# A change to a kernel

A Trainium2 kernel in raw Bass for eight cores. Each change is traced through the code before it is run; then its result is given, and at the end why.

## The inputs

From the reference program:

~~~python
kernel_name = 'mk_conv_seq_d2_conv_nchw64_778ff8'
_drawn_inputs = setup_inputs
def setup_inputs(seed: int = 0):
    np.random.seed(seed)
    _w = jnp.asarray
    def _rec_inputs():
        import jax
        import jax.numpy as jnp
        _gk = jax.random.key(seed)
        x = -0.0009438 + 1 * jax.random.normal(jax.random.fold_in(_gk, 1), (2, 64, 96, 96), jnp.float32)
        return x
    x = _rec_inputs()
    def _L0_conv_setup():
        import jax, jax.numpy as jnp
        import numpy as np
        B, C, IC, H, W = (2, 64, 32, 96, 96)
        key = jax.random.key(seed)
        ks = jax.random.split(key, 8)
        s_in = 1.0 / np.sqrt(C)
        s_ic = 1.0 / np.sqrt(IC)
        return {'x': jax.random.normal(ks[0], (B, C, H, W), dtype=jnp.float32), 'Wg': jax.random.uniform(ks[1], (IC, C), jnp.float32, -s_in, s_in), 'bg': jax.random.uniform(ks[2], (IC,), jnp.float32, -s_in, s_in), 'Wt': jax.random.uniform(ks[3], (IC, C), jnp.float32, -s_in, s_in), 'bt': jax.random.uniform(ks[4], (IC,), jnp.float32, -s_in, s_in), 'Wp': jax.random.uniform(ks[5], (IC, C), jnp.float32, -s_in, s_in), 'bp': jax.random.uniform(ks[6], (IC,), jnp.float32, -s_in, s_in), 'Wo': jax.random.uniform(ks[7], (C, IC), jnp.float32, -s_ic, s_ic), 'bo': jax.random.uniform(jax.random.fold_in(key, 9), (C,), jnp.float32, -s_ic, s_ic)}
    _L0_conv_all = _L0_conv_setup()
    _L0_conv_in = {k: v for k, v in _L0_conv_all.items() if k in ('Wg', 'bg', 'Wt', 'bt', 'Wp', 'bp', 'Wo', 'bo', )}
    del _L0_conv_all
    def _L1_conv_setup():
        import jax, jax.numpy as jnp
        import numpy as np
        key = jax.random.key(seed)
        ks = jax.random.split(key, 7)
        B, C, H, W = (4, 64, 64, 64)
        C8 = C // 8
        return {'x': jax.random.normal(ks[0], (B, C, H, W), dtype=jnp.float32), 'Wq': jax.random.normal(ks[1], (C8, C), dtype=jnp.float32) * 0.05, 'bq': jax.random.normal(ks[2], (C8,), dtype=jnp.float32) * 0.05, 'Wk': jax.random.normal(ks[3], (C8, C), dtype=jnp.float32) * 0.05, 'bk': jax.random.normal(ks[4], (C8,), dtype=jnp.float32) * 0.05, 'Wv': jax.random.normal(ks[5], (C, C), dtype=jnp.float32) * 0.05, 'bv': jax.random.normal(ks[6], (C,), dtype=jnp.float32) * 0.05}
    _L1_conv_all = _L1_conv_setup()
    _L1_conv_in = {k: v for k, v in _L1_conv_all.items() if k in ('Wq', 'bq', 'Wk', 'bk', 'Wv', 'bv', )}
    del _L1_conv_all
    return {
        "x": x,
        "L0_conv_Wg": _L0_conv_in["Wg"],
        "L0_conv_bg": _L0_conv_in["bg"],
        "L0_conv_Wt": _L0_conv_in["Wt"],
        "L0_conv_bt": _L0_conv_in["bt"],
        "L0_conv_Wp": _L0_conv_in["Wp"],
        "L0_conv_bp": _L0_conv_in["bp"],
        "L0_conv_Wo": _L0_conv_in["Wo"],
        "L0_conv_bo": _L0_conv_in["bo"],
        "L1_conv_Wq": _L1_conv_in["Wq"],
        "L1_conv_bq": _L1_conv_in["bq"],
        "L1_conv_Wk": _L1_conv_in["Wk"],
        "L1_conv_bk": _L1_conv_in["bk"],
        "L1_conv_Wv": _L1_conv_in["Wv"],
        "L1_conv_bv": _L1_conv_in["bv"],
    }
def setup_inputs(seed=0):
    import zlib
    import numpy as np
    out = dict(_drawn_inputs(seed))
    spreads = {}
    factors = {'L0_conv_bt': 4.802, 'L0_conv_bp': 8.0, 'L1_conv_bq': 8.0, 'L1_conv_bk': 8.0}
    for name, (base, spread) in spreads.items():
        noise = np.random.default_rng([zlib.crc32(name.encode()), seed]).standard_normal(out[name].shape)
        drawn = base * np.exp(spread * noise) if base else spread * noise
        out[name] = jnp.asarray(drawn.astype(out[name].dtype))
    for name, factor in factors.items():
        out[name] = (out[name] * factor).astype(out[name].dtype)
    return out
~~~

## The kernel

This version passes the check below. Parts that the changes do not touch are left out, as marked.

~~~python
from contextlib import ExitStack
import concourse.bass as bass
from concourse import mybir
F32 = mybir.dt.float32
F32R = mybir.dt.float32r
ALU = mybir.AluOpType
ACT = mybir.ActivationFunctionType
AX = mybir.AxisListType
CORES = 8
C = 64
D = 32
DQ = 8
BANK = 512
K = 128
P3 = 3 * D
W_T, W_P, W_QK = 0, 2 * P3, 4 * P3
W_G = W_QK + 4 * D
W_V = W_G + 2 * D
W_O = W_V + 2 * C
W_BG = W_O + 4 * C
W_BV = W_BG + D
W_BT = W_BV + C
W_BP, W_BQK, W_BO = W_BT + 1, W_BT + 2, W_BT + 3
W_LOW, W_BLOW = W_BT + 4, W_BT + 5
W_COLS = W_BT + 6
def attention_kernel(nc, x, wpack, out):
    H = x.shape[1]
    N = 2 * H
    OWN = out.shape[1]
    T = N // 128
    TH = T // 2
    CH = H // BANK
    assert H % BANK == 0 and N % 128 == 0
    PARTS = CH
    PW = H // PARTS
    AU = -(-H // (2 * BANK))
    AW = [H // (4 * AU) * 2 + 2 * (u < H % (4 * AU) // 4) for u in range(AU)]
    A_AT = [2 * sum(AW[:u]) for u in range(AU)]
    A_UNITS = T * AU
    A_LEAD = 3
    assert 2 * sum(AW) == H and max(AW) <= BANK
    UW = 3 * BANK
    THIRDS = N // (2 * UW)
    QW = UW // 4
    QZ = BANK - QW
    ZE = 4
    P_SLOTS = 4
    TT = T // THIRDS
    B_UNITS = THIRDS * T * 2
    assert THIRDS * 2 * UW == N
    X1 = H // QW
    X_SETS = X1 // 4
    X_SET = H // X_SETS
    VT = 4
    V_JOBS = TH // VT
    CHANGE = [("qk", 0), ("qk", 1), ("qk", 2), ("v", 0), *[("x1", k) for k in range(4, 8)], ("qk", 3), ("v", 1),
              ("x1", 8), ("x1", 9), ("qk", 4), ("x1", 10), ("qk", 5), ("x1", 11), ("qk", 6), ("qk", 7), ("v", 2),
              ("qk", 8), ("qk", 9), ("scores", 0), ("qk", 10), ("qk", 11)]
    QK_BANKS = 3
    V_EARLY = sum(name == "v" for name, _ in CHANGE)
    V_AFTER = {j: V_EARLY + j - 1 for j in range(1, 1 + V_JOBS - V_EARLY)}
    assert X1 == 12 and V_JOBS % V_EARLY == 0
    BLOCKS = N // BANK
    OWN_BLOCKS = OWN // BANK
    EXTRA = OWN - OWN_BLOCKS * BANK
    assert OWN_BLOCKS == 2 and 0 < EXTRA <= 128
    first_a, first_b = list(range(3)), list(range(CH, CH + 3))
    others = [k for k in range(BLOCKS) if k not in first_a + first_b]
    others.sort(key=lambda k: k % CH // (CH // 3))
    CHUNKS = [first_a[:2], first_b[:2], [first_a[2], first_b[2]]] + [others[k:k + 2] for k in range(0, len(others), 2)]
    NJ = len(CHUNKS)
    OWN_CHUNKS = 3
    JW = 2 * BANK
    X_RING = 2
    P_EARLY, P_LATE = 2, 4
    P_RING = P_EARLY + P_LATE
    KEPT = 12
    PIECES = [(k, c) for k in range(OWN_BLOCKS) for c in range(2)]
    PW1 = BANK // 2
    BUFFERS = 3
    GT1 = 4
    GROUPS = [range(t, t + GT1) for t in range(0, T - GT1, GT1)] + [range(T - 4, T - 2), range(T - 2, T - 1), range(T - 1, T)]
    NG = len(GROUPS)
    GROUP_OF = {t: i for i, tiles in enumerate(GROUPS) for t in tiles}
    assert T % GT1 == 0 and KEPT % GT1 == 0
    FLUSHES = [range(t, t + 8) for t in range(0, T - 8, 8)] + [range(T - 8, T - 2), range(T - 2, T)]
    NF = len(FLUSHES)
    FLUSH_OF = {t: i for i, tiles in enumerate(FLUSHES) for t in tiles}
    FLUSH_AFTER = {(tiles.stop + 1, 7 if tiles.stop < T - 2 else 4): i for i, tiles in enumerate(FLUSHES[:-1])}
    FILL_AFTER = {}
    for t in range(T - 1):
        tiles = GROUPS[GROUP_OF[t]]
        late, n = t >= T - 8, t - tiles.start
        for piece in range(len(PIECES)):
            if n == 0:
                at = tiles.stop, 5 + piece
            elif late and len(tiles) == GT1:
                at = tiles.stop + (n + 1) // 2, (0, 0, 4, 0)[n] + piece
            else:
                at = tiles.stop + n, piece if late else 2 * piece
            assert at not in FILL_AFTER
            FILL_AFTER[at] = (t, piece)
    assert list(FILL_AFTER) == sorted(FILL_AFTER)
    SLOTS = []
    for t in range(T):
        for j in range(NJ):
            SLOTS.append(("scores", t, j))
            if (t, j) in FLUSH_AFTER:
                SLOTS.append(("flush", FLUSH_AFTER[t, j], 0))
    SLOTS.append(("flush", NF - 1, 0))
    ctx = ExitStack()
    with ctx:
        def sb(name, shape, dt=F32, stack=ctx):
            return stack.enter_context(nc.sbuf_tensor(name, shape, dt))
        def sem(name):
            return ctx.enter_context(nc.semaphore(name))
        w = sb("w", [128, W_COLS])
        w_half = sb("w_half", [128, 2, P3])
        ident = sb("ident", [128, 128])
        ones = sb("ones", [128, D])
        warm = sb("warm", [128, 128])
        warm_exp = sb("warm_exp", [128, 1])
        x_sb = sb("x_sb", [128, H])
        th = sb("th", [K, N], F32R)
        psd = sb("psd", [K, N], F32R)
        with ExitStack() as l0:
            ph = sb("ph", [K, N], F32R, l0)
            gT = sb("gT", [128, T * D], F32, l0)
            part = sb("part", [128, T, AU], F32, l0)
            negmax = sb("negmax", [128, T], F32, l0)
            nmh = sb("nmh", [128, T], F32R, l0)
            nml = sb("nml", [128, T], F32, l0)
            nmT = sb("nmT", [TT, THIRDS, 2, 128], F32R, l0)
            with ExitStack() as pass_a:
                absd = sb("absd", [128, AU, 2, BANK], F32, pass_a)
                raw = sb("raw", [P3, 2, BANK], F32, pass_a)
            with ExitStack() as pass_b:
                p0 = sb("p0", [128, P_SLOTS, UW], F32, pass_b)
                psum_p = sb("psum_p", [128, 2, 2, 4, QW], F32, pass_b)
                z_sb = sb("z_sb", [128, 2, QW], F32, pass_b)
                yn = sb("yn", [128, 2 * THIRDS, QW], F32, pass_b)
        with ExitStack() as l1:
            vT = sb("vT", [128, T * C], F32, l1)
            p1_early = sb("p1_early", [128, P_EARLY, 2, JW], F32, l1)
            p1_third = sb("p1_third", [128, X_RING, JW], F32, l1)
            p1_extra = sb("p1_extra", [128, KEPT, 2, EXTRA], F32, l1)
            vw = sb("vw", [128, KEPT, OWN_CHUNKS, C], F32, l1)
            negm = sb("negm", [128, 2, GT1, NJ], F32, l1)
            ssum = sb("ssum", [128, 2, GT1, NJ], F32, l1)
            factor = sb("factor", [128, 2, GT1, NJ], F32, l1)
            scaled = sb("scaled", [128, 2, GT1, NJ], F32, l1)
            least = sb("least", [128, 2, GT1], F32, l1)
            tile_sum = sb("tile_sum", [128, 2, GT1], F32, l1)
            inv = sb("inv", [128, 2, GT1], F32, l1)
            weight = sb("weight", [128, GT1, OWN_CHUNKS], F32, l1)
            with ExitStack() as change:
                qk_hi = sb("qk_hi", [128, QK_BANKS, QW], F32R, change)
# ... lines 158 to 160 left out
        ps = ctx.enter_context(nc.psum_tensor("ps", [128, 8, BANK], F32))
# ... lines 162 to 167 left out
        late_hi, late_lo, g_done = sem("late_hi"), sem("late_lo"), sem("g_done")
        nm_done, nm_hi, nm_lo, nm_t, nm_copied = (sem(n) for n in ("nm_done", "nm_hi", "nm_lo", "nm_t", "nm_copied"))
        nm_in = [sem(f"nm_in{k}") for k in range(THIRDS)]
        st_mm, p_exp, p_summed, p_used = sem("st_mm"), sem("p_exp"), sem("p_summed"), sem("p_used")
        y_copied, z_mm, z_copied, z_inv, y_done = (sem(n) for n in ("y_copied", "z_mm", "z_copied", "z_inv", "y_done"))
        wo_mm, x1_done = sem("wo_mm"), sem("x1_done")
# ... lines 174 to 183 left out
        def job_bank(k):
            return (k - len(jobs)) % 8
        GT = 3
        BLOCK_UNITS = BANK // 128 * AU
        AT_UNIT = {}
# ... lines 189 to 192 left out
        for k in range(THIRDS - 1):
            AT_UNIT[AU * TT * (k + 1) + 18] = ("maxima", k)
        free = [BLOCK_UNITS * k + 18 for k in range(BLOCKS) if BLOCK_UNITS * k + 18 not in AT_UNIT]
        for k in range(TH // GT):
            AT_UNIT[free[k]] = ("g", GT * k)
        A_ORDER = [("diff", 0)]
        issued, since = 1, BANK
        for g in range(A_UNITS):
            since = 0 if g in AT_UNIT else since + 1
            lead = min(A_LEAD - 1 if since < 3 else A_LEAD, 1 + g // 2)
            ahead = range(issued, min(g + lead + 1, A_UNITS))
            issued += len(ahead)
            A_ORDER += [("sum", g)] + ([AT_UNIT[g]] if since == 0 else []) + [("diff", k) for k in ahead]
        RING = [item for item in A_ORDER if item[0] != "sum"]
        LATE = [item for item in RING if item[0] in ("theta", "phi")]
        stacks = {"theta": (th, W_T, 1, W_BT), "phi": (ph, W_P, 2, W_BP)}
        def ring_banks(d):
            return ps[:, 4 * (d % 2) + 2:4 * (d % 2) + 4, :]
        def stack_weights(name, k):
            half = k // CH
            return w[:, stacks[name][1] + half * P3:stacks[name][1] + (half + 1) * P3]
        def block_of_x(k):
            return x_sb[:, k % CH * BANK:(k % CH + 1) * BANK]
        def split_target(name, c):
            if name in ("sum", "diff"):
                at = int(name == "diff") * H + c * BANK
                return psd[0:P3, at:at + BANK], 2, W_BP if name == "sum" else None
            dst, _, lo, bias = stacks[name]
            return dst[0:P3, c * BANK:(c + 1) * BANK], lo, bias
        def by_array(g):
            return g % (2 * T) // 2 % ZE == ZE - 1
        def unit(g):
            return ps[:, 3 * (g % 2):3 * (g % 2) + 3, :]
        def v_bank(k):
            return ps[:, 7 if k <= V_EARLY else 6 + (k - V_EARLY - 1) % 2, :]
        def buffer(r):
            return ps[:, 2 * (r % BUFFERS):2 * (r % BUFFERS) + 2, :]
        def count(r, kind):
            return sum(s[0] == kind for s in SLOTS[:r + 1])
        def place(t):
            return GROUP_OF[t] % 2, t - GROUPS[GROUP_OF[t]].start
        def p1(t):
            return p1_early[:, t % P_RING] if t % P_RING < P_EARLY else p1_late[:, t % P_RING - P_EARLY]
        block = ctx.enter_context(nc.Block())
        @block.sync
        def _(sp):
# ... lines 239 to 241 left out
            for third in range(THIRDS):
                if third < THIRDS - 1:
                    sp.wait_ge(d_read, RING.index(("maxima", third)) + 1)
                else:
                    sp.wait_ge(nm_copied, 1)
                for k in range(2):
                    sp.dma_start(th[P3 + k:P3 + k + 1, third * TT * 128:(third + 1) * TT * 128].bitcast(F32)
                                 .rearrange("a (t n) -> a t n", n=128),
                                 nmT[:, third, k, :].bitcast(F32)).then_inc(nm_in[third], 16)
            def move(dst, group, at, end):
                h = group % 2
                return sp.dma_start(dst[0:D, h * H + at:h * H + end].bitcast(F32),
                                    qk[D * group:D * group + D, at:end].bitcast(F32))
            sp.wait_ge(q_zero, 1)
            for k in range(X_SETS):
# ... lines 257 to 263 left out
            parts = [(k * BANK, (k + 1) * BANK, own_added, k + 1) for k in range(OWN_BLOCKS)]
            parts += [(OWN_BLOCKS * BANK, OWN, flush_added, NF)]
            for at, end, done, n in parts:
                sp.wait_ge(done, n)
                sp.dma_start(out[:, at:end], x_sb[:, at:end]).then_inc(result_out, 16)
            sp.wait_ge(result_out, 16 * len(parts))
        @block.tensor
        def _(pe):
# ... lines 272 to 275 left out
            pe.wait_ge(w_half_done, 4)
            for k, (name, c) in enumerate(jobs):
                if k >= 8:
                    pe.wait_ge(proj_lo, k - 7)
                if name == "sum":
                    pe.wait_ge(x_in[c], 16)
                lhs = w_half[:, int(name == "diff"), :] if name in ("sum", "diff") else stack_weights(name, c)
                nc.tensor.matmul(ps[0:P3, job_bank(k), :], lhs, block_of_x(c), start=True, stop=True).then_inc(proj_mm, 1)
            pe.wait_ge(rest_zero, 2)
            def half_unit(k, g, banks):
                t, u = divmod(g, AU)
                for c in range(2):
                    col = A_AT[u] + c * AW[u]
                    mm = nc.tensor.matmul(banks[:, c, 0:AW[u]], th[:, t * 128:(t + 1) * 128],
                                          psd[:, k * H + col:k * H + col + AW[u]], start=True, stop=True)
                return mm
            for n, (name, k) in enumerate(A_ORDER):
                if name == "sum":
                    if k >= 2:
                        pe.wait_ge(s_max, k - 1)
                    half_unit(0, k, ps[:, 4 * (k % 2):4 * (k % 2) + 2, :]).then_inc(s_mm, 1)
                    continue
                d = RING.index((name, k))
                if d >= 2:
                    pe.wait_ge(d_read, d - 1)
                banks = ring_banks(d)
                if name == "diff":
                    if k % BLOCK_UNITS == 0 and k >= 2 * BLOCK_UNITS:
                        pe.wait_ge(late_lo, LATE.index(("theta", k // BLOCK_UNITS)) + 1)
                    if k < 2:
                        pe.wait_ge(proj_lo, len(jobs) - (0 if k else 4))
                    mm = half_unit(1, k, banks)
                elif name == "maxima":
                    pe.wait_ge(ident_done, 1)
                    pe.wait_ge(nm_lo, k + 1)
                    nc.tensor.transpose(banks[0:TT, 0, 0:128], nmh[:, k * TT:(k + 1) * TT].bitcast(F32), ident[:, :])
                    mm = nc.tensor.transpose(banks[0:TT, 0, 128:256], nml[:, k * TT:(k + 1) * TT], ident[:, :])
                elif name == "g":
                    for t in range(GT):
                        mm = nc.tensor.matmul(banks[:, 0, t * 2 * D:(t + 1) * 2 * D],
                                              x_sb[:, (k + t) * 128:(k + t + 1) * 128], w[:, W_G:W_G + 2 * D],
                                              start=True, stop=True)
                else:
                    mm = nc.tensor.matmul(banks[0:P3, 0, :], stack_weights(name, k), block_of_x(k),
                                          start=True, stop=True)
                mm.then_inc(d_mm, 1)
            pe.wait_ge(s_max, A_UNITS)
            pe.wait_ge(d_read, len(RING))
            pe.wait_ge(late_lo, len(LATE))
            pe.wait_ge(ones_rows, 1)
            pe.wait_ge(ones_done, 1)
            pe.wait_ge(g_done, 1)
            def scores0(g):
                third, i = divmod(g, 2 * T)
                t, h = divmod(i, 2)
                if i == 0:
                    pe.wait_ge(nm_in[third], 32)
                for c in range(3):
                    at = (third * 2 + h) * UW + c * BANK
                    mm = nc.tensor.matmul(unit(g)[:, c, :], ph[:, t * 128:(t + 1) * 128], th[:, at:at + BANK],
                                          start=True, stop=True)
                mm.then_inc(st_mm, 1)
            def products0(g):
                i = g % (2 * T)
                t = i // 2
                for q in range(4):
                    mm = nc.tensor.matmul(ps[D * q:D * q + D, 6 + g % 2, 0:QW], gT[:, t * D:(t + 1) * D],
                                          p0[:, g % P_SLOTS, q * QW:(q + 1) * QW],
                                          start=(i < 2), stop=False, skip_group_check=True)
                if by_array(g):
                    for q in range(4):
                        mm = nc.tensor.matmul(ps[D * q:D * q + D, 6 + g % 2, QW:BANK], ones[:, :],
                                              p0[:, g % P_SLOTS, (q + 1) * QW - QZ:(q + 1) * QW],
                                              start=False, stop=False, skip_group_check=True)
                mm.then_inc(p_used, 1)
            def column_sums(third):
                pe.wait_ge(p_summed, (third + 1) * 2 * T)
                pe.wait_ge(y_copied, third + 1)
                for u in range(2):
                    for q in range(4):
                        nc.tensor.matmul(ps[D * q:D * q + D, 6 + u, QW:BANK], ones[:, :],
                                         psum_p[:, third % 2, u, q, QW - QZ:QW],
                                         start=False, stop=True, skip_group_check=True)
                for u in range(2):
                    for q in range(4):
                        mm = nc.tensor.matmul(ps[D * q:D * q + D, 6 + u, 0:QW - QZ], ones[:, :],
                                              psum_p[:, third % 2, u, q, 0:QW - QZ],
                                              start=True, stop=True, skip_group_check=True)
                mm.then_inc(z_mm, 1)
            def project_out(k):
                if k >= 4:
                    pe.wait_ge(x1_done, k - 3)
                pe.wait_ge(y_done, 2 * THIRDS - 2 + k // 4)
                for h in range(2):
                    mm = nc.tensor.matmul(ps[C * h:C * h + C, k % 4, 0:QW],
                                          w[:, W_O + C * (k % 4):W_O + C * (k % 4 + 1)],
                                          yn[:, THIRDS * h + k // 4, :], start=True, stop=True)
                mm.then_inc(wo_mm, 1)
            scores0(0)
            scores0(1)
            k = THIRDS - 1
            pe.wait_ge(nm_lo, k + 1)
            nc.tensor.transpose(ps[0:TT, 6, 0:128], nmh[:, k * TT:(k + 1) * TT].bitcast(F32), ident[:, :])
            nc.tensor.transpose(ps[0:TT, 6, 128:256], nml[:, k * TT:(k + 1) * TT], ident[:, :]).then_inc(nm_t, 1)
            for g in range(B_UNITS):
                third, i = divmod(g, 2 * T)
                pe.wait_ge(p_exp, g + 1)
                if g + 2 < B_UNITS:
                    scores0(g + 2)
                if third and i == 0:
                    continue
                if third and i == 1:
                    column_sums(third - 1)
                    pe.wait_ge(z_copied, third)
                    products0(g - 1)
                if g == 0:
                    pe.wait_ge(nm_copied, 1)
                products0(g)
                if g == B_UNITS - 2:
                    project_out(0)
            def project_qk(k):
                if k >= QK_BANKS:
                    pe.wait_ge(qk_done, k - QK_BANKS + 1)
                pe.wait_ge(x1_done, k + 1)
                nc.tensor.matmul(ps[:, 4 + k % QK_BANKS, 0:QW], w[:, W_QK:W_QK + 4 * D],
                                 x_sb[:, k * QW:(k + 1) * QW], start=True, stop=True).then_inc(qk_mm, 1)
            def project_v(k):
                if k == V_EARLY + 1:
                    pe.wait_ge(qk_done, X1)
                elif k:
                    pe.wait_ge(v_out, k if k <= V_EARLY else k - 1)
                pe.wait_ge(x1_done, -(-(k + 1) * VT * 128 // QW))
                for t in range(VT):
                    mm = nc.tensor.matmul(v_bank(k)[:, t * 2 * C:(t + 1) * 2 * C],
                                          x_sb[:, (k * VT + t) * 128:(k * VT + t + 1) * 128],
                                          w[:, W_V:W_V + 2 * C], start=True, stop=True)
                mm.then_inc(v_mm, 1)
            for k in range(1, 4):
                project_out(k)
            column_sums(THIRDS - 1)
            def scores1(r):
                _, t, j = SLOTS[r]
                if t == 0 and j in (0, 3, 6):
                    pe.wait_ge(q_in[j // 3], 16 * (3 if j == 0 else 2))
                for c in range(2):
                    at = CHUNKS[j][c] * BANK
                    mm = nc.tensor.matmul(buffer(r)[:, c, :], th[:, t * 128:(t + 1) * 128], psd[:, at:at + BANK],
                                          start=True, stop=True)
                mm.then_inc(t_mm, 1)
            for name, k in CHANGE:
                if name == "x1":
                    project_out(k)
                elif name == "qk":
                    if k == 2:
                        pe.wait_ge(z_copied, THIRDS)
                    project_qk(k)
                elif name == "v":
                    project_v(k)
                else:
                    scores1(k)
            def fill(t, piece):
                k, c = PIECES[piece]
                if piece == 0:
                    pe.wait_ge(*((vw_done, GROUP_OF[t] + 1) if t < T - 1 else (last_vw_done, 1)))
                for h in range(2):
                    mm = nc.tensor.matmul(ps[C * h:C * h + C, 6 + k, c * PW1:(c + 1) * PW1], vw[:, t % KEPT, h, :],
                                          p1(t)[:, h, k * BANK + c * PW1:k * BANK + (c + 1) * PW1],
                                          start=(t == 0 and c == 0), stop=(t == T - 1), skip_group_check=True)
                mm.then_inc(fill_mm, 1)
            for r, (kind, t, j) in enumerate(SLOTS):
                if r >= BUFFERS:
                    if SLOTS[r - BUFFERS][0] == "scores":
                        pe.wait_ge(t_exp, count(r - BUFFERS, "scores"))
                    else:
                        pe.wait_ge(flush_added, count(r - BUFFERS, "flush"))
                if kind == "flush":
                    tiles = FLUSHES[t]
                    pe.wait_ge(extra_kept, tiles.stop)
                    pe.wait_ge(vw_done, GROUP_OF[min(tiles.stop, T - 1) - 1] + 1)
                    for n in tiles:
                        if n == T - 1:
                            for piece in range(len(PIECES)):
                                fill(T - 1, piece)
                        for h in range(2):
                            mm = nc.tensor.matmul(buffer(r)[C * h:C * h + C, 0, 0:EXTRA], vw[:, n % KEPT, 2, :],
                                                  p1_extra[:, n % KEPT, h, :], start=(n == tiles.start),
                                                  stop=(n == tiles.stop - 1))
                    mm.then_inc(flush_mm, 1)
                    continue
                if t == 0 and j == 2:
                    pe.wait_ge(qk_done, X1)
                if t == 0 and j in V_AFTER:
                    project_v(V_AFTER[j])
                if t == 1 and j == 0:
                    pe.wait_ge(k_in, 32)
                    pe.wait_ge(v_out, V_JOBS)
                if r:
                    scores1(r)
                if (t, j) in FILL_AFTER:
                    fill(*FILL_AFTER[t, j])
        @block.scalar
        def _(act):
            act.wait_ge(warm_zero, 1)
            nc.scalar.activation(warm_exp[:, :], warm[:, 0:1], ACT.Exp)
            act.wait_ge(w_in, 16)
            for k, (name, c) in enumerate(jobs):
                dst, _, bias = split_target(name, c)
                act.wait_ge(proj_mm, k + 1)
                if bias is None:
                    ins = nc.scalar.activation(dst, ps[0:P3, job_bank(k), :], ACT.Copy)
                else:
                    ins = nc.scalar.activation(dst, ps[0:P3, job_bank(k), :], ACT.Identity, bias=w[0:P3, bias:bias + 1])
                ins.then_inc(proj_hi, 1)
            def maxima_out(k, bank):
                return nc.scalar.activation(nmT[:, k], bank[0:TT, 0:256].rearrange("p (r n) -> p r n", r=2), ACT.Copy)
            for d, (name, k) in enumerate(RING):
                act.wait_ge(d_mm, d + 1)
                banks = ring_banks(d)
                if name == "diff":
                    u = k % AU
                    if k >= AU:
                        act.wait_ge(s_max, k - AU + 1)
                    nc.scalar.activation(absd[:, u, :, 0:AW[u]], banks[:, :, 0:AW[u]], ACT.Abs).then_inc(d_read, 1)
                elif name == "maxima":
                    maxima_out(k, banks[:, 0, :]).then_inc(d_read, 1)
                elif name == "g":
                    nc.scalar.activation(
                        gT[:, :].rearrange("p (h t d) -> p h t d", h=2, d=D)[:, :, k:k + GT, :],
                        banks[:, 0, 0:2 * GT * D].rearrange("p (t h d) -> p h t d", h=2, d=D), ACT.Copy)\
                        .then_inc(d_read, 1)
                else:
                    n = LATE.index((name, k))
                    bias = stacks[name][3]
                    if n >= 2:
                        act.wait_ge(late_lo, n - 1)
                    nc.scalar.activation(raw[:, n % 2, :], banks[0:P3, 0, :], ACT.Identity,
                                         bias=w[0:P3, bias:bias + 1]).then_inc(d_read, 1)
            def products_out(third):
                act.wait_ge(p_used, (third + 1) * 2 * T)
                nc.scalar.activation(yn[:, third * 2:third * 2 + 2, :], ps[:, 6:8, 0:QW], ACT.Copy).then_inc(y_copied, 1)
            def sums_out(third):
                act.wait_ge(z_mm, third + 1)
                if third:
                    act.wait_ge(y_done, 2 * third)
                nc.scalar.activation(z_sb[:, :, 0:QW - QZ], ps[:, 6:8, 0:QW - QZ], ACT.Copy)
                nc.scalar.activation(z_sb[:, :, QW - QZ:QW], ps[:, 6:8, QW:BANK], ACT.Copy).then_inc(z_copied, 1)
            for g in range(B_UNITS):
                third, i = divmod(g, 2 * T)
                if g == 2:
                    act.wait_ge(nm_t, 1)
                    maxima_out(THIRDS - 1, ps[:, 6, :]).then_inc(nm_copied, 1)
                if third and i == 2:
                    products_out(third - 1)
                if third and i == 4:
                    sums_out(third - 1)
                act.wait_ge(st_mm, g + 1)
                if g >= P_SLOTS:
                    act.wait_ge(p_used, g - P_SLOTS + 1)
                    act.wait_ge(p_summed, g - P_SLOTS + 1)
                nc.scalar.activation(p0[:, g % P_SLOTS, :], unit(g).rearrange("p a n -> p (a n)"), ACT.Exp)\
                    .then_inc(p_exp, 1)
            products_out(THIRDS - 1)
            sums_out(THIRDS - 1)
            def qk_high(k):
                act.wait_ge(qk_mm, k + 1)
                if k >= QK_BANKS:
                    act.wait_ge(qk_done, k - QK_BANKS + 1)
                nc.scalar.activation(qk_hi[:, k % QK_BANKS, :], ps[:, 4 + k % QK_BANKS, 0:QW], ACT.Identity,
                                     bias=w[:, W_BLOW:W_BLOW + 1], scale=w[:, W_LOW:W_LOW + 1]).then_inc(qk_hi_done, 1)
            def v_copy(k):
                act.wait_ge(v_mm, k + 1)
                nc.scalar.activation(vT[:, :].rearrange("p (h t d) -> p h t d", h=2, d=C)[:, :, k * VT:(k + 1) * VT, :],
                                     v_bank(k).rearrange("p (t h d) -> p h t d", h=2, d=C), ACT.Copy).then_inc(v_out, 1)
            for name, k in CHANGE:
                if name == "qk":
                    qk_high(k)
                elif name == "v":
                    v_copy(k)
            def factors(i):
                act.wait_ge(m_diff, i + 1)
                f = factor[:, i % 2, 0:len(GROUPS[i]), :]
                nc.scalar.activation(f, f, ACT.Exp).then_inc(m_exp, 1)
            def last_factors():
                s = (NG - 1) % 2
                act.wait_ge(m_min, NG)
                act.wait_ge(vw_done, NG - 2)
                nc.scalar.activation(factor[:, s, 0, :], negm[:, s, 0, :], ACT.Exp, bias=least[:, s, 0:1], scale=-1.0)\
                    .then_inc(m_exp, 1)
            for r, (kind, t, j) in enumerate(SLOTS):
                if kind == "flush":
                    continue
                s, n = place(t)
                if t and j == 0 and n == 0:
                    factors(GROUP_OF[t] - 1)
                    if GROUP_OF[t] >= 2:
                        act.wait_ge(m_scaled, GROUP_OF[t] - 1)
                act.wait_ge(t_max, count(r, "scores"))
                scores = buffer(r).rearrange("p a n -> p (a n)")
                if j < 2:
                    if j == 0 and t == P_EARLY:
                        act.wait_ge(k_in, 32)
                    if j == 0 and t >= P_RING:
                        act.wait_ge(fill_mm, len(PIECES) * (t - P_RING + 1))
                    to = p1(t)[:, j, :]
                elif j == 2:
                    if t >= X_RING:
                        act.wait_ge(extra_kept, t - X_RING + 1)
                    to = p1_third[:, t % X_RING, :]
                else:
                    to = scores
                nc.scalar.activation(to, scores, ACT.Exp, bias=negm[:, s, n, j:j + 1],
                                     accum_out=ssum[:, s, n, j:j + 1]).then_inc(t_exp, 1)
                if t == 0 and j + 1 in V_AFTER:
                    v_copy(V_AFTER[j + 1])
            last_factors()
        @block.vector
        def _(dve):
            nc.vector.memset(warm[:, :], 0.0).then_inc(warm_zero, 1)
            dve.wait_ge(w_in, 16)
            for h in range(2):
                r = slice(C * h, C * h + C)
                wp = w[r, W_P + h * P3:W_P + (h + 1) * P3]
                for k in range(2):
                    nc.vector.tensor_scalar(w_half[r, k, :], wp, -0.5 if h and k else 0.5, None, ALU.mult)\
                        .then_inc(w_half_done, 1)
            for k, (name, c) in enumerate(jobs):
                dst, lo, bias = split_target(name, c)
                r = slice(D * lo, D * lo + D)
                dve.wait_ge(proj_hi, k + 1)
                if bias is None:
                    ins = nc.vector.tensor_tensor(dst[r, :], ps[r, job_bank(k), :], dst[r, :].bitcast(F32), ALU.subtract)
                else:
                    ins = nc.vector.scalar_tensor_tensor(
                        out=dst[r, :], in0=ps[r, job_bank(k), :], scalar=w[r, bias:bias + 1],
                        in1=dst[r, :].bitcast(F32), op0=ALU.add, op1=ALU.subtract)
                ins.then_inc(proj_lo, 1)
            def maxima(k):
                cols = slice(k * TT, (k + 1) * TT)
                dve.wait_ge(s_max, AU * TT * (k + 1))
                nc.vector.tensor_reduce(negmax[:, cols], part[:, cols, :], AX.X, ALU.max, negate=True).then_inc(nm_done, 1)
                dve.wait_ge(nm_done, k + 1)
                nc.vector.tensor_copy(nmh[:, cols], negmax[:, cols]).then_inc(nm_hi, 1)
                dve.wait_ge(nm_hi, k + 1)
                nc.vector.tensor_tensor(nml[:, cols], negmax[:, cols], nmh[:, cols].bitcast(F32), ALU.subtract)\
                    .then_inc(nm_lo, 1)
            for g in range(A_UNITS):
                t, u = divmod(g, AU)
                dve.wait_ge(s_mm, g + 1)
                dve.wait_ge(d_read, RING.index(("diff", g)) + 1)
                d = absd[:, u, :, 0:AW[u]]
                nc.vector.tensor_tensor_reduce(
                    out=d, in0=ps[:, 4 * (g % 2):4 * (g % 2) + 2, 0:AW[u]], in1=d, scale=1.0, scalar=-3.0e38,
                    op0=ALU.add, op1=ALU.max, accum_out=part[:, t, u:u + 1]).then_inc(s_max, 1)
                if t % TT == 0 and t and u == 1:
                    maxima(t // TT - 1)
            maxima(THIRDS - 1)
            def normalise(third, u):
                n = 2 * third + u + 1
                dve.wait_ge(z_copied, third + 1)
                dve.wait_ge(y_copied, third + 1)
                nc.vector.reciprocal(z_sb[:, u, :], z_sb[:, u, :]).then_inc(z_inv, 1)
                dve.wait_ge(z_inv, n)
                y = yn[:, third * 2 + u, :]
                nc.vector.tensor_tensor(y, y, z_sb[:, u, :], ALU.mult).then_inc(y_done, 1)
            for g in range(B_UNITS):
                third, i = divmod(g, 2 * T)
                if third and i in (4, 6):
                    normalise(third - 1, i // 2 - 2)
                dve.wait_ge(p_exp, g + 1)
                n = QW - QZ if by_array(g) else QW
                mine = p0[:, g % P_SLOTS, :].rearrange("p (q n) -> p q n", q=4)[:, :, 0:n]
                total = psum_p[:, third % 2, g % 2, :, 0:n]
                if i < 2:
                    if third >= 2:
                        dve.wait_ge(z_mm, third - 1)
                    nc.vector.tensor_copy(total, mine).then_inc(p_summed, 1)
                else:
                    dve.wait_ge(p_summed, g - 1)
                    nc.vector.tensor_tensor(total, mine, total, ALU.add).then_inc(p_summed, 1)
            def add_x(k):
                dve.wait_ge(wo_mm, k + 1)
                xs = x_sb[:, k * QW:(k + 1) * QW]
                nc.vector.scalar_tensor_tensor(out=xs, in0=ps[:, k % 4, 0:QW], scalar=w[:, W_BO:W_BO + 1],
                                               in1=xs, op0=ALU.add, op1=ALU.add).then_inc(x1_done, 1)
            def chunk_max(r):
                _, t, j = SLOTS[r]
                s, n = place(t)
                dve.wait_ge(t_mm, count(r, "scores"))
                nc.vector.tensor_reduce(negm[:, s, n, j:j + 1], buffer(r).rearrange("p a n -> p (a n)"),
                                        AX.X, ALU.max, negate=True).then_inc(t_max, 1)
            def qk_split(k):
                dve.wait_ge(qk_hi_done, k + 1)
                nc.vector.scalar_tensor_tensor(
                    out=qk[:, k * QW:(k + 1) * QW], in0=ps[:, 4 + k % QK_BANKS, 0:QW], scalar=w[:, W_BQK:W_BQK + 1],
                    in1=qk_hi[:, k % QK_BANKS, :].bitcast(F32), op0=ALU.add, op1=ALU.subtract).then_inc(qk_done, 1)
# ... lines 671 to 686 left out
            def group_min(i):
                n = len(GROUPS[i])
                dve.wait_ge(t_max, GROUPS[i].stop * NJ)
                nc.vector.tensor_reduce(least[:, i % 2, 0:n], negm[:, i % 2, 0:n, :], AX.X, ALU.min).then_inc(m_min, 1)
            def invert(i):
                n = len(GROUPS[i])
                dve.wait_ge(m_sum, i + 1)
                if i >= 2:
                    dve.wait_ge(vw_done, i - 1)
                nc.vector.reciprocal(inv[:, i % 2, 0:n], tile_sum[:, i % 2, 0:n]).then_inc(m_inv, 1)
            def inverse(i):
                n = len(GROUPS[i])
                dve.wait_ge(m_scaled, i + 1)
                nc.vector.tensor_reduce(tile_sum[:, i % 2, 0:n], scaled[:, i % 2, 0:n, :], AX.X, ALU.add).then_inc(m_sum, 1)
                invert(i)
            def last_inverse():
                s = (NG - 1) % 2
                dve.wait_ge(m_exp, NG)
                dve.wait_ge(t_exp, T * NJ)
                nc.vector.tensor_tensor_reduce(out=scaled[:, s, 0, :], in0=factor[:, s, 0, :], in1=ssum[:, s, 0, :],
                                               scale=1.0, scalar=0.0, op0=ALU.mult, op1=ALU.add,
                                               accum_out=tile_sum[:, s, 0:1]).then_inc(m_sum, 1)
                invert(NG - 1)
            def weigh_last_v():
                s = (NG - 1) % 2
                dve.wait_ge(m_inv, NG)
                dve.wait_ge(v_done, V_JOBS // V_EARLY)
                for j in range(OWN_CHUNKS):
                    ins = nc.vector.tensor_scalar(vw[:, (T - 1) % KEPT, j, :], vT[:, (T - 1) * C:T * C],
                                                  factor[:, s, 0, j:j + 1], inv[:, s, 0:1], ALU.mult, ALU.mult)
                ins.then_inc(last_vw_done, 1)
            def add_own(k):
                dve.wait_ge(fill_mm, len(PIECES) * (T - 1) + 2 * (k + 1))
                xs = x_sb[:, k * BANK:(k + 1) * BANK]
                nc.vector.tensor_tensor(xs, ps[:, 6 + k, :], xs, ALU.add).then_inc(own_added, 1)
# ... lines 722 to 742 left out
        def _(pool):
# ... lines 744 to 766 left out
            pool.wait_ge(d_read, RING.index(("g", TH - GT)) + 1)
            pool.wait_ge(late_lo, len(LATE))
            tiles = gT[:, :].rearrange("p (t d) -> p t d", d=D)
            nc.gpsimd.tensor_tensor(tiles, tiles, w[:, W_BG:W_BG + D].unsqueeze(1).broadcast_to((128, T, D)), ALU.add)\
# ... lines 771 to 774 left out
            def differences(i):
                n, s = len(GROUPS[i]), i % 2
                pool.wait_ge(m_min, i + 1)
                if i >= 2:
                    pool.wait_ge(vw_done, i - 1)
                nc.gpsimd.tensor_tensor(factor[:, s, 0:n, :], least[:, s, 0:n].unsqueeze(2).broadcast_to((128, n, NJ)),
                                        negm[:, s, 0:n, :], ALU.subtract).then_inc(m_diff, 1)
            def scale_sums(i):
                n, s = len(GROUPS[i]), i % 2
                pool.wait_ge(m_exp, i + 1)
                pool.wait_ge(t_exp, GROUPS[i].stop * NJ)
                nc.gpsimd.tensor_tensor(scaled[:, s, 0:n, :], factor[:, s, 0:n, :], ssum[:, s, 0:n, :], ALU.mult)\
                    .then_inc(m_scaled, 1)
            def weigh_v(i):
# ... lines 789 to 797 left out
                if tiles.start >= KEPT:
                    pool.wait_ge(flush_mm, FLUSH_OF[tiles.stop - 1 - KEPT] + 1)
                    pool.wait_ge(fill_mm, len(PIECES) * (tiles.stop - KEPT))
                nc.gpsimd.tensor_tensor(
                    vw[:, at:at + n, :, :],
# ... lines 803 to 811 left out
            for t in range(T):
# ... lines 813 to 817 left out
                if t >= KEPT:
                    pool.wait_ge(flush_mm, FLUSH_OF[t - KEPT] + 1)
                pool.wait_ge(t_exp, t * NJ + OWN_CHUNKS)
                nc.gpsimd.tensor_copy(p1_extra[:, t % KEPT, :, :],
                                      p1_third[:, t % X_RING, :].rearrange("p (h n) -> p h n", h=2)[:, :, 0:EXTRA])\
# ... lines 823 to 834 left out
        for at, W, b, low in ((D * half, Wq, bq, 1), (D * (2 + half), Wk, bk, 2)):
# ... lines 836 to 850 left out
def kernel(**inputs):
# ... lines 852 to 855 left out
    B, _, HH, WW = a["x"].shape
    N = HH * WW
# ... lines 858 to 871 left out
    aps = [nc.dram_tensor(n, v.shape, mybir.dt.from_np(v.dtype), kind="ExternalInput").ap() for n, v in maps[0].items()]
    out = nc.dram_tensor("out", (2 * C, own // 2), F32, kind="ExternalOutput").ap()
# ... lines 874 to 879 left out
~~~

## The check

Each version is built for the chip and then run in the instruction-level simulator with its race detector on. The run must end, and the outputs must be finite and agree with the reference within bounds. A version can fail by a data race, a semaphore race, a deadlock, NaN or inf, wrong values, a read of memory that it has not written, or a refusal by the build. The simulator fills memory that was never written with NaN and refuses most reads of bytes that still belong to an earlier tile.

## Change 1, to the kernel above

~~~diff
--- before.py
+++ after.py
@@ -74,39 +74,34 @@
     X_RING = 2
     P_EARLY, P_LATE = 2, 4
     P_RING = P_EARLY + P_LATE
-    KEPT = 12
+    KEPT = 8
     PIECES = [(k, c) for k in range(OWN_BLOCKS) for c in range(2)]
     PW1 = BANK // 2
     BUFFERS = 3
     GT1 = 4
-    GROUPS = [range(t, t + GT1) for t in range(0, T - GT1, GT1)] + [range(T - 4, T - 2), range(T - 2, T - 1), range(T - 1, T)]
+    GROUPS = [range(0, 1), range(1, 2), range(2, 4)] + [range(t, t + GT1) for t in range(GT1, T - GT1, GT1)]
+    GROUPS += [range(T - 4, T - 2), range(T - 2, T - 1), range(T - 1, T)]
     NG = len(GROUPS)
     GROUP_OF = {t: i for i, tiles in enumerate(GROUPS) for t in tiles}
     assert T % GT1 == 0 and KEPT % GT1 == 0
-    FLUSHES = [range(t, t + 8) for t in range(0, T - 8, 8)] + [range(T - 8, T - 2), range(T - 2, T)]
+    FLUSHES = [range(t, t + GT1) for t in range(0, T, GT1)]
     NF = len(FLUSHES)
     FLUSH_OF = {t: i for i, tiles in enumerate(FLUSHES) for t in tiles}
-    FLUSH_AFTER = {(tiles.stop + 1, 7 if tiles.stop < T - 2 else 4): i for i, tiles in enumerate(FLUSHES[:-1])}
-    FILL_AFTER = {}
+    FLUSH_AT = {min(tiles.stop + GT1, T - 2): i for i, tiles in enumerate(FLUSHES[:-1])}
+    READY = 6
+    FILL_AFTER, at = {}, 0
     for t in range(T - 1):
-        tiles = GROUPS[GROUP_OF[t]]
-        late, n = t >= T - 8, t - tiles.start
+        ready = GROUPS[GROUP_OF[t]].stop * NJ + READY
         for piece in range(len(PIECES)):
-            if n == 0:
-                at = tiles.stop, 5 + piece
-            elif late and len(tiles) == GT1:
-                at = tiles.stop + (n + 1) // 2, (0, 0, 4, 0)[n] + piece
-            else:
-                at = tiles.stop + n, piece if late else 2 * piece
-            assert at not in FILL_AFTER
-            FILL_AFTER[at] = (t, piece)
-    assert list(FILL_AFTER) == sorted(FILL_AFTER)
+            at = max(at + (2 if ready < (T - 4) * NJ else 1), ready)
+            if at < T * NJ:
+                FILL_AFTER[divmod(at, NJ)] = (t, piece)
     SLOTS = []
     for t in range(T):
+        if t in FLUSH_AT:
+            SLOTS.append(("flush", FLUSH_AT[t], 0))
         for j in range(NJ):
             SLOTS.append(("scores", t, j))
-            if (t, j) in FLUSH_AFTER:
-                SLOTS.append(("flush", FLUSH_AFTER[t, j], 0))
     SLOTS.append(("flush", NF - 1, 0))
     ctx = ExitStack()
     with ctx:
@@ -377,22 +372,21 @@
             pe.wait_ge(nm_lo, k + 1)
             nc.tensor.transpose(ps[0:TT, 6, 0:128], nmh[:, k * TT:(k + 1) * TT].bitcast(F32), ident[:, :])
             nc.tensor.transpose(ps[0:TT, 6, 128:256], nml[:, k * TT:(k + 1) * TT], ident[:, :]).then_inc(nm_t, 1)
-            for g in range(B_UNITS):
-                third, i = divmod(g, 2 * T)
-                pe.wait_ge(p_exp, g + 1)
-                if g + 2 < B_UNITS:
-                    scores0(g + 2)
-                if third and i == 0:
-                    continue
-                if third and i == 1:
+            for pair in range(B_UNITS // 2):
+                third, t = divmod(pair, T)
+                for g in (2 * pair, 2 * pair + 1):
+                    pe.wait_ge(p_exp, g + 1)
+                    if g + 2 < B_UNITS:
+                        scores0(g + 2)
+                if pair == 0:
+                    pe.wait_ge(nm_copied, 1)
+                if third and t == 0:
                     column_sums(third - 1)
                     pe.wait_ge(z_copied, third)
-                    products0(g - 1)
-                if g == 0:
-                    pe.wait_ge(nm_copied, 1)
-                products0(g)
-                if g == B_UNITS - 2:
+                products0(2 * pair)
+                if pair == B_UNITS // 2 - 1:
                     project_out(0)
+                products0(2 * pair + 1)
             def project_qk(k):
                 if k >= QK_BANKS:
                     pe.wait_ge(qk_done, k - QK_BANKS + 1)
@@ -452,10 +446,12 @@
                     tiles = FLUSHES[t]
                     pe.wait_ge(extra_kept, tiles.stop)
                     pe.wait_ge(vw_done, GROUP_OF[min(tiles.stop, T - 1) - 1] + 1)
+                    if t == NF - 1:
+                        for n in (T - 2, T - 1):
+                            for piece in range(len(PIECES)):
+                                if (n, piece) not in FILL_AFTER.values():
+                                    fill(n, piece)
                     for n in tiles:
-                        if n == T - 1:
-                            for piece in range(len(PIECES)):
-                                fill(T - 1, piece)
                         for h in range(2):
                             mm = nc.tensor.matmul(buffer(r)[C * h:C * h + C, 0, 0:EXTRA], vw[:, n % KEPT, 2, :],
                                                   p1_extra[:, n % KEPT, h, :], start=(n == tiles.start),
@@ -526,7 +522,7 @@
                     maxima_out(THIRDS - 1, ps[:, 6, :]).then_inc(nm_copied, 1)
                 if third and i == 2:
                     products_out(third - 1)
-                if third and i == 4:
+                if third and i == 3:
                     sums_out(third - 1)
                 act.wait_ge(st_mm, g + 1)
                 if g >= P_SLOTS:
~~~

### Trace

1. Hunks in order.
 - Constants: `KEPT` goes from 12 to 8 (resizes `vw`, `p1_extra`). `GROUPS` starts with 1, 1, 2 tiles. `FLUSHES` holds four tiles each. `READY` gives a new `FILL_AFTER`, and by `FLUSH_AT` a flush comes at the start of a tile in `SLOTS`.
 - Tensor engine, layer 0: products run in pairs (banks 6 and 7, `p_used`, `p_exp`).
 - Last flush: issues the fills that found no slot.
 - Scalar engine: `sums_out` moves from i == 4 to i == 3.

2. Sizes: N = 9216, H = 4608, T = 72, NJ = 9, THIRDS = 3, B_UNITS = 432, EXTRA = 128. NG becomes 3+16+3 = 22. FLUSHES has 18 entries, and FLUSH_AT is {8:0, 12:1, ..., 68:15, 70:16}. No key collides, since 68+4 is clipped to 70 and 64+4 is 68. SLOTS[0] is still ("scores",0,0), so the early scores1(0) matches.

3. Can the paired loop starve `p0`? Pair p waits `p_exp` 2p+1, issues scores0(2p+2), waits 2p+2, issues scores0(2p+3), then products 2p and 2p+1. Exp 2p+1 needs `p_used >= 2p-2`, which pair p-2 supplies. Pair 0: exps 0 and 1 need nothing. At g = 2 the Scalar engine waits `nm_t`, incremented before the loop, and copies the maxima out. The Tensor engine waits `nm_copied` before products0(0) touches bank 6. Scores0(g+2) overwrites unit(g) only after `p_exp` g+1. No starvation.

4. Third boundary, pair 72 (g = 144, 145). The Tensor engine issues scores 146 and 147, then column_sums(0) waits `p_summed >= 144` and `y_copied >= 1`. The Scalar engine at g = 146 runs products_out(0) with `p_used >= 144`, complete after pair 71. It then runs exp 146 (needs `p_used >= 143`), and at g = 147 runs sums_out(0) on `z_mm` 1. That increments `z_copied`, on which products0(144) waits. Exp 147 needs `p_used >= 144`, already met. Banks 6 and 7 are read only between the waits. For third 1, sums_out waits `y_done` 2, which normalise(0) gave long before. There is no cycle, nor any open bank conflict.

5. Is the accumulation start preserved? products0 with i = 0 and 1 starts banks 6 and 7; column sums finish and are copied first. The same matmul order holds per bank.

6. Last pair 215: `p_exp` 432 is waited before project_out(0) writes bank 0. Unit 430 occupied banks 0 to 2, and its exp is done. `y_done >= 4` comes from thirds 0 and 1. products0(431) then follows; `products_out(2)` waits 432.

7. Does the smaller `KEPT` move aliased SBUF into something live? Offsets from the common base of l0 and l1:
 - l0: ph to 36864, gT to 46080, nmT to 51456, p0 to 76032, psum_p to 100608, z_sb to 103680, yn to 112896.
 - l1 now: vT to 18432, p1_early to 34816, p1_third to 43008, p1_extra to 51200, vw to 57344, small tensors to about 58640, qk_hi to about 63248. The declaration of `qk` is left out; at H fp32 after qk_hi it would end near 81680.
 qk_hi lands in p0 slot 1, the first qk columns in slots 1 and 2. project_qk(0) follows products0(431) on the Tensor engine, where the Trainium skill states that matmuls complete in program order, and it waits `x1_done`, which the Vector engine increments after its last `p0` read. qk reaches psum_p only at k = 8; `z_copied >= THIRDS` is waited at k == 2. yn is not reached. `p1_late` is also left out; tile 2 waits `k_in`, 32.

8. Fill slots by hand, step 2. Tile 0: ready 1*9+6 = 15, so 15, 17, 19, 21. Tile 1: 24 to 30. Tile 2: 42 to 48; tile 3: 50 to 56. Tile 4: 78 to 84, tile 7 to 108; tile 8 starts at 114. Each group of four uses 32 of 36 slots.
 Exp of tile t needs the fills of tile t-6, and scores run at most three slots ahead. Tile 10 (slot 90) needs tile 4, done at 84. Tile 13 (117) needs tile 7, done at 108. Tile 9 (81) needs tile 3, done at 56. None is late.

9. Tail. Tile 63 ends at 612. Group 64..67 has ready 618, step 1: tile 64 at 618..621, tile 67 at 630..633. Tiles 68 and 69: 636..643. Tile 70: 645, 646, 647, and piece 3 at 648 is dropped. Tile 70's exp (630) needs tile 64 and tile 71's (639) needs tile 65, done at 625. The last flush issues fill(70,3), then fill(71,0..3). Is any fill lost or doubled? The test `not in FILL_AFTER.values()` selects exactly those five, so `fill_mm` reaches 288 in ascending tile order and `add_own` counts 286 and 288 hold.

10. First fill in banks 6 and 7 now comes at (1,6). The v projections used these banks until job 8; `pe.wait_ge(v_out, V_JOBS)` stands at (1,0). Closed.

11. Reuse of eight slots. Pool's copy for tile 8 waits flush 0, which the Tensor engine issues at the start of tile 8 on `extra_kept >= 4` and `vw_done >= 3` (groups 0 to 2, through tile 3). That needs nothing of tile 8. weigh_v of tiles 8..11 waits flush_mm 1 and fill_mm 16, all issued by slot 56 and tile 8. Group 68..69 waits flush_mm 16 (flush 15, at tile 68) and fill_mm 248. Flush 16 at tile 70 needs vw_done 19 (tiles to 67), which the fill at 618 already needed.

12. `weigh_last_v` writes vw slot 71%8 = 7, held by tile 63, with no wait on flush or fill. Is it ordered? It waits `m_inv` NG, after `t_exp` of all 648 chunks. The chunks of tile 71 come from matmuls issued after flush 15 and after fill(63) at 612. Tensor matmuls complete in order, so `t_mm` carries the order to the Vector engine.

13. Group parity with one-tile groups: negm of group i overwrites i-2. The Scalar engine waited `m_diff` for i-2 at the start of group i-1, and a score three slots back lies in group i-1 (nine slots at least). ssum: `m_scaled >= i-1` is waited. factor: `vw_done >= i-1`. The last group, 21, has slot 1; last_factors waits `vw_done >= 20`, covering group 19.

14. Does weigh_v(0), now due around tile 1, see vT with its bias? The body of weigh_v and the Pool and Vector loops that place inverse, flush additions and v biases are left out in part. Old one-tile groups at the end used the same helpers, with the fill at (71,5); now at (1,6), later in the tile. No printed line contradicts it.

15. Flush buffers: the scores three slots after a flush wait `flush_added`; the flush itself waits `t_exp` of r-3. Each flush starts its own accumulation with `start=(n == tiles.start)`. The final output waits NF = 18.

16. Weighing: no fault shows. The riskiest new access is the last `vw` write over tile 63, closed by `dve.wait_ge(t_mm, count(r, "scores"))` behind flush 15. Residual risk sits in the unseen Pool and Vector loops around the early groups. The forecast is a pass.

Verdict before the run: it passes the check (chance of passing: 82 in 100).

### Result

The version passed the check. It also gave the right result on a Trainium2 chip.

## Why change 1 passed

A near version deadlocked:

~~~text
DeadlockException: Deadlock detected!
simulate(): machine quiescent with 6 timeline(s) still parked — deadlock:
  Core 0: DVE is stuck at I-17885 (TensorTensor, kernel.py:716): fill_mm (Sem170) is 287 and must be >= 288. Everything found on this core that adds to it has run; PE I-9317 (Matmult, kernel.py:434) is the last in program order.
  Core 0: SP is stuck at I-87 (DMACopy, kernel.py:262): own_added (Sem173) is 1 and must be >= 2. DVE I-17885 (TensorTensor, kernel.py:716) would add 1, but DVE is stuck at it.
[cut]
~~~

From that version to this one:

~~~diff
--- before.py
+++ after.py
@@ -95,5 +95,6 @@
         for piece in range(len(PIECES)):
             at = max(at + (2 if ready < (T - 4) * NJ else 1), ready)
-            FILL_AFTER[divmod(at, NJ)] = (t, piece)
+            if at < T * NJ:
+                FILL_AFTER[divmod(at, NJ)] = (t, piece)
     SLOTS = []
     for t in range(T):
~~~

The place most likely to break was the last fill of tile 70. Its `ready` is 71·9 + 6 = 645, so its four pieces take `at` = 645, 646, 647 and 648. With T·NJ = 648, the last is `divmod(648, 9)` = (72, 0), and no score slot has t = 72.

`if at < T * NJ:` keeps that piece out of `FILL_AFTER`. The last flush tests `(n, piece) not in FILL_AFTER.values()`, so it issues fill(70, 3) and then the four pieces of tile 71. The total is 72·4 = 288, which `add_own(1)` awaits: `len(PIECES) * (T - 1) + 2 * (k + 1)` = 284 + 4.

Without the guard, as in the near version, (70, 3) is stored under (72, 0). The score loop never reaches that key, and the last flush takes the piece as already placed. One increment is missing: the message has `fill_mm` at 287 with 288 needed, every contributor run, and SP parked behind `own_added` at 1 of 2.

The rule comes from the code: each piece must be issued exactly once, by a reachable slot or by the last flush. The message confirms the count.

The trace in hindsight. Step 9 decided it: it placed tile 70 at 645 to 648, saw piece 3 dropped at 648, and found that the last flush issues exactly the five missing fills, reaching 288. Step 14 is loose on one point: of the two old one-tile groups only tile 70 had its first fill at (71, 5), while the fills of tile 71 wait `last_vw_done`, given by `weigh_last_v`, and came in the last flush. Step 14 rested on left-out Pool and Vector lines; step 7 on an inferred layout, with `p1_late` and the declaration of `qk` left out. `EXTRA` = 128 in step 2 also rests on an unprinted `own`. The passes in the simulator and on the chip settle the doubt of step 14 about the early groups for this version.

To carry over. When a rewritten schedule stores work under computed slots and a tail issues what is missing from the table, run the last entries by hand: an entry past the last reachable slot must stay out of the table, and the issued total must reach the largest wait.
